# A change to a kernel

A Trainium2 kernel in raw Bass. Each change is traced through the code before it is run; then its result is given, and at the end why.

## The inputs

From the reference program:

~~~python
kernel_name = 'mk_xattn_ffn_d1_seqx_r8_0a059a'
~~~

The reference program's inputs, by name, type and shape:

~~~text
x: float32 [4, 256, 256]
ctx_1024: float32 [4, 256, 128]
L0_xattn_in_proj_w: float32 [256, 128]
L0_xattn_conv_w: float32 [256, 4]
L0_xattn_conv_b: float32 [256]
L0_xattn_x_proj_w: float32 [40, 256]
L0_xattn_dt_proj_w: float32 [256, 8]
L0_xattn_dt_proj_b: float32 [256]
L0_xattn_A_log: float32 [256, 16]
L0_xattn_D: float32 [256]
L0_ffn_Wg: float32 [256, 8]
L0_ffn_w1: float32 [8, 256, 1024]
L0_ffn_w2: float32 [8, 1024, 256]
~~~

## The kernel

This version passes the check below. Parts that the changes do not touch are left out, as marked.

~~~python
from contextlib import ExitStack
import numpy as np
import concourse.bass as bass
from concourse import mybir
F32 = mybir.dt.float32
F32R = mybir.dt.float32r
BF16 = mybir.dt.bfloat16
U32 = mybir.dt.uint32
ALU = mybir.AluOpType
ACT = mybir.ActivationFunctionType
AX = mybir.AxisListType
P = 128
B, L, DM = 4, 256, 256
DC = 128
DI, DS, TAPS, DR = 256, 16, 4, 8
EC = DI // P
T = B * L
TILES = T // P
HALVES = 2
HT = T // HALVES
HTILES = HT // P
HB = B // HALVES
NE, TOPK, DFF = 8, 2, 1024
CAP = (5 * T * TOPK // NE + 3) // 4
SLOTS = NE * CAP
ET = (CAP + P - 1) // P
EROWS = [min(P, CAP - t * P) for t in range(ET)]
FC = DFF // P
KC = DM // P
ROW = DM + 2
DROPPED = 8192.0
EPS = 1e-5
CB, DTB, DSK, ALOG, NCH = 0, 1, 2, 3, 3 + DS
CID, CTRI, CDST = 0, P, 2 * P
CIOTA = CDST + TILES
NCONST = CIOTA + NE
BC = 2 * DS
XPC = 3 * BC + DR
WP = 4
FP = FC // WP
RING = 4
SUMS = 2
AHEAD = RING + 1
PROJ, DELTA, ZTURN, TURN, LOGIT, COUNT = 4, 6, 9, 2, 4, 9
W1_LATER = 4
SILU = RING + 1
def halves(hb):
    return slice(hb * HT, (hb + 1) * HT)
def build(nc, x, ctx_t, inproj_t, xproj_t, dtproj_t, conv_w, chan, wg, w1, w2, consts, slot_numbers, sel,
          out):
    xe_dram = nc.dram_tensor("expert_rows", [SLOTS, ROW], F32, kind="Internal").ap()
    with ExitStack() as ctx:
        def alloc(stack, name, shape, dt=F32):
            return stack.enter_context(nc.sbuf_tensor(name, shape, dt))
        def sb(name, shape, dt=F32):
            return alloc(ctx, name, shape, dt)
        cst = sb("cst", [P, NCONST])
        ident = cst[:, CID:CID + P]
        ch = sb("ch", [P, EC, NCH])
        x1 = sb("x1", [P, TILES, DM])
        wgs = sb("wgs", [P, KC, NE])
        w1raw = sb("w1raw", [P, KC, DFF])
        w2raw = sb("w2raw", [P, FC, DM])
        w1hi = sb("w1hi", [P, KC, DFF], F32R)
        w1lo = sb("w1lo", [P, KC, DFF], F32R)
        anegs = sb("anegs", [P, EC, DS])
        diagd = sb("diagd", [P, EC, P])
        tri = sb("tri", [P, P], BF16)
        ones = sb("ones", [P, P], BF16)
        onesf = sb("onesf", [P, P])
        fill = sb("fill", [P, ROW])
        nhalf = sb("nhalf", [P, TILES])
        stats = sb("stats", [P, TILES, 6])
        mvz = sb("mvz", [P, TILES, 2])
        mvx = sb("mvx", [P, TILES, 2])
        vz = sb("vz", [P, TILES])
        rz = sb("rz", [P, TILES])
        nmz = sb("nmz", [P, TILES])
        vx = sb("vx", [P, TILES])
        rx = sb("rx", [P, TILES])
        nmx = sb("nmx", [P, TILES])
        lg = sb("lg", [P, TILES, NE])
        top = sb("top", [P, TILES, NE])
        etop = sb("etop", [P, TILES, NE])
        topi = sb("topi", [P, TILES, NE], U32)
        topf = sb("topf", [P, TILES, TOPK])
        rsum = sb("rsum", [P, TILES])
        oh = sb("oh", [P, TILES, TOPK, NE])
        ohc = sb("ohc", [P, TILES, TOPK, NE])
        cum = sb("cum", [P, HTILES, NE])
        multi = sb("multi", [P, TILES, NE], BF16)
        pos = sb("pos", [P, TILES, TOPK])
        slot = sb("slot", [P, TILES, TOPK])
        key = sb("key", [P, HTILES])
# ... lines 95 to 102 left out
        def sm(name, shape, dt=F32):
            return alloc(scan_mem, name, shape, dt)
# ... lines 105 to 117 left out
        spr = [sm(f"spr{i}", [P, EC, HT]) for i in range(HALVES)]
        bsb = [sm(f"bsb{i}", [P, HT]) for i in range(RING)]
        dbu = [sm(f"dbu{i}", [P, EC, HT]) for i in range(RING)]
        da = [sm(f"da{i}", [P, EC, HT]) for i in range(RING)]
        h = [sm(f"h{i}", [P, EC, HT]) for i in range(RING)]
        hc = [sm(f"hc{i}", [P, EC, HT]) for i in range(2)]
        inps = proj[:, 0:DI]
# ... lines 125 to 140 left out
        ps = ctx.enter_context(nc.psum_tensor("ps", [P, 8, HT], F32))
        y = ps[:, 0:2, :].rearrange("p b (t e) -> p (b t) e", e=DI)
        WORK, CBANK, BBANK = 2, 4, 6
        PBANK, DBANK = [BBANK, WORK], [WORK, WORK + 1, WORK + 1, WORK]
        s = {n: ctx.enter_context(nc.semaphore(n)) for n in (
# ... lines 146 to 163 left out
            sp.dma_start(wgs[:], wg).then_inc(s["small_in"], 16)
            sp.dma_start(sels[:], sel).then_inc(s["sel_in"], 16)
            sp.wait_ge(s["fill_made"], 1)
            sp.dma_start(xe_dram.rearrange("(t p) r -> p t r", p=P),
                         fill[:, None, :].to_broadcast([P, SLOTS // P, ROW])).then_inc(s["xe_filled"], 16)
            sp.wait_ge(s["delta_done"], EC * HALVES)
            sp.dma_start(w1raw[:], w1[0]).then_inc(s["w1_in"], 16)
            sp.wait_ge(s["zt_psum"], TILES // 2)
            sp.dma_start(w2raw[:], w2[0]).then_inc(s["w2_in"], 16)
            def rows_in(e):
                sp.dma_start(xe[:, 0:2, :], xe_dram[e * CAP:e * CAP + 2 * P].rearrange("(t p) r -> p t r", p=P)).then_inc(s["xe_in"], 16)
                sp.dma_start(xe[0:EROWS[2], 2, :], xe_dram[e * CAP + 2 * P:(e + 1) * CAP]).then_inc(s["xe_in"], 16)
            sp.dma_start(numbers[:], slot_numbers).then_inc(s["numbers_in"], 16)
            sp.wait_ge(s["scattered0"], 16 * HTILES * TOPK)
            rows_in(0)
            for hb in range(HALVES):
                sp.wait_ge(s["x1_done"], 2 * hb + 2)
                sp.dma_start(out[halves(hb)].rearrange("(t p) d -> p t d", p=P),
                             x1[:, hb * HTILES:(hb + 1) * HTILES, :]).then_inc(s["x1_out"], 16)
            for e in range(1, NE):
                if e == 1:
                    sp.wait_ge(s["scattered1"], 16 * HTILES * TOPK)
                    sp.dma_start(meta0[:, 0:2, :], xe_dram[0:2 * P, DM:ROW].rearrange("(t p) r -> p t r", p=P)
                                 ).then_inc(s["meta_in"], 16)
                    sp.dma_start(meta0[0:EROWS[2], 2, :], xe_dram[2 * P:CAP, DM:ROW]
                                 ).then_inc(s["meta_in"], 16)
                sp.wait_ge(s["xet_psum"], e - 1 + KC)
                if e > 1:
                    sp.wait_ge(s["meta_done"], 2 * e)
                rows_in(e)
                sp.wait_ge(s["w1hi_done"], WP * e)
                sp.wait_ge(s["w1lo_done"], WP * e)
                sp.wait_ge(s["h_psum"], FC * (e - 1) + W1_LATER)
                sp.dma_start(w1raw[:], w1[e]).then_inc(s["w1_in"], 16)
                sp.wait_ge(s["w2hi_done"], WP * e)
                sp.wait_ge(s["w2lo_done"], WP * e)
                sp.dma_start(w2raw[:], w2[e]).then_inc(s["w2_in"], 16)
            sp.wait_ge(s["x1_out"], 16 * HALVES)
            sp.wait_ge(s["res_out"], 16 * NE * ET)
        @block.gpsimd
        def _(pool):
            nc.gpsimd.memset(onesf[:], 1.0)
            nc.gpsimd.memset(ones[:], 1.0)
            nc.gpsimd.memset(nhalf[:], -0.5)
            nc.gpsimd.memset(fill[:, 0:DM + 1], 0.0)
            nc.gpsimd.memset(fill[:, DM + 1:ROW], DROPPED).then_inc(s["fill_made"], 1)
            pool.sem_inc(s["dbu_done"], RING + 2)
            pool.wait_ge(s["z_stats"], 1)
            pool.wait_ge(s["fill_made"], 1)
            nc.gpsimd.tensor_tensor(rz[:], vz[:], nhalf[:], ALU.pow).then_inc(s["z_rstd"], 1)
            def max_plus_exp(hb):
                for c in range(EC):
                    pool.wait_ge(s["sp_relu"], hb * EC + c + 1)
                    pool.wait_ge(s["sp_exp"], hb * EC + c + 1)
                    nc.gpsimd.tensor_tensor(spr[hb][:, c, :], spr[hb][:, c, :], spe[hb][:, c, :], ALU.add
                                            ).then_inc(s["sp_sum"], 1)
            def delta_u(hb, chunks):
                for c in chunks:
                    pool.wait_ge(s["delta_done"], EC * hb + c + 1)
                    nc.gpsimd.tensor_tensor(du[:, c, halves(hb)], delta[:, c, halves(hb)],
                                            u[:, c, halves(hb)], ALU.mult).then_inc(s["du_done"], 1)
            def step(hb, g, r):
                pool.wait_ge(s["b_done"], g + 1)
                pool.wait_ge(s["scan_done"], g + 1)
                nc.gpsimd.tensor_tensor(dbu[r][:], du[:, :, halves(hb)],
                                        bsb[r][:, None, :].to_broadcast([P, EC, HT]), ALU.mult
                                        ).then_inc(s["dbu_done"], 1)
            def steps(hb, lo, hi):
                with pool.Fori(lo, hi) as i:
                    for r in range(RING):
                        step(hb, RING * i + r, r)
            def row_rstd(hb):
                tiles = slice(hb * HTILES, (hb + 1) * HTILES)
                pool.wait_ge(s["ln_var"], hb + 1)
                nc.gpsimd.tensor_tensor(rx[:, tiles], vx[:, tiles], nhalf[:, tiles], ALU.pow
                                        ).then_inc(s["ln_rstd"], 1)
            def send(hb):
                pool.wait_ge(s["gates_done"], hb + 1)
                pool.wait_ge(s["slots_done"], hb + 1)
                for j in range(hb * HTILES, (hb + 1) * HTILES):
                    pool.wait_ge(s["xn_done"], j + 1)
                    for k in range(TOPK):
                        nc.gpsimd.indirect_dma_start(
                            xe_dram, bass.IndirectOffsetOnAxis(ap=sloti[:, j, k:k + 1], axis=0),
                            xrow[:, j, k, :], None, bounds_check=SLOTS - 1, oob_is_err=False
                        ).then_inc(s[f"scattered{hb}"], 16)
            max_plus_exp(0)
            delta_u(0, [0])
            pool.wait_ge(s["du_done"], EC)
            for g in range(2, RING):
                step(0, g, g)
            steps(0, 1, 3)
            max_plus_exp(1)
            steps(0, 3, 4)
            delta_u(1, range(EC))
            pool.wait_ge(s["du_done"], EC * HALVES)
            steps(1, 4, 6)
            row_rstd(0)
            steps(1, 6, 8)
            pool.wait_ge(s["xe_filled"], 16)
            send(0)
            row_rstd(1)
            pool.wait_ge(s["xe_in"], 32)
            send(1)
            def low_w2(e, m):
                fs = slice(m * FP, (m + 1) * FP)
                pool.wait_ge(s["w2hi_done"], WP * e + m + 1)
                nc.gpsimd.tensor_tensor(w2lo[:, fs, :], w2raw[:, fs, :], w2hi[:, fs, :].bitcast(F32),
                                        ALU.subtract).then_inc(s["w2lo_done"], 1)
            def fetch(e):
                pool.wait_ge(s["meta_done"], 2 * (e + 1))
                if e >= 1:
                    pool.wait_ge(s["res_out"], 16 * ET * e)
                for t in range(ET):
                    nc.gpsimd.indirect_dma_start(
                        so_far[0:EROWS[t], t, :], None, out,
                        bass.IndirectOffsetOnAxis(ap=dst[0:EROWS[t], e * ET + t, :], axis=0),
                        bounds_check=T - 1, oob_is_err=False).then_inc(s[f"so_far_in{t}"], 16)
            def send_results(e):
                for t in range(ET):
                    pool.wait_ge(s["r_done"], ET * e + t + 1)
                    nc.gpsimd.indirect_dma_start(
                        out, bass.IndirectOffsetOnAxis(ap=dst[0:EROWS[t], e * ET + t, :], axis=0),
                        eo[0:EROWS[t], t, :], None, bounds_check=T - 1, oob_is_err=False
                    ).then_inc(s["res_out"], 16)
            pool.wait_ge(s["xthi_done"], KC)
            nc.gpsimd.memset(so_far[:], 0.0).then_inc(s["so_far_set"], 1)
            pool.wait_ge(s["so_far_set"], 1)
            pool.wait_ge(s["x1_out"], 16 * HALVES)
            for e in range(NE):
                pool.wait_ge(s["w2_in"], 16 * (e + 1))
                for m in range(WP // 2 if e == NE - 1 else WP):
                    low_w2(e, m)
                    if m == WP // 2 - 1 and e >= 1:
                        send_results(e - 1)
                fetch(e)
            send_results(NE - 1)
        @block.scalar
        def _(act):
            act.dma_start(cwb, conv_w[None, :, :].to_broadcast([P, TAPS, DI])).then_inc(s["cw_in"], 16)
            act.dma_start(ch[:], chan).then_inc(s["ch_in"], 16)
            act.dma_start(xps[:], xproj_t).then_inc(s["small_in"], 16)
            def conv_silu(hb):
                for c in range(EC):
                    act.wait_ge(s["conv_psum"], hb * EC + c + 1)
                    nc.scalar.activation(u[:, c, halves(hb)], ps[:, WORK + c, :], ACT.Silu,
                                         bias=ch[:, c, CB:CB + 1]).then_inc(s["u_done"], 1)
            def parts(hb):
                act.wait_ge(s["xp_psum"], hb + 1)
                nc.scalar.activation(dtlo[3 * BC:3 * BC + DR, halves(hb)],
                                     ps[3 * BC:3 * BC + DR, PBANK[hb], :], ACT.Copy
                                     ).then_inc(s["dtlo_done"], 1)
                if hb:
                    act.wait_ge(s["stack_done"], hb)
                    nc.scalar.activation(rest[:], ps[0:3 * BC, PBANK[hb], :], ACT.Copy)
                nc.scalar.activation(stack[:, halves(hb)], ps[0:3 * BC, PBANK[hb], :], ACT.Copy
                                     ).then_inc(s["hi_done"], 1)
            def z_silu(tiles):
                for j in tiles:
                    ins = nc.scalar.activation(zs[:, j, :], xnat[:, j, :], ACT.Silu,
                                               bias=nmz[:, j:j + 1], scale=rz[:, j:j + 1])
                ins.then_inc(s["zs_done"], 1)
            def exps(hb, c):
                q = hb * EC + c
                v = ps[:, DBANK[q], :]
                act.wait_ge(s["dt_psum"], q + 1)
                nc.scalar.activation(spe[hb][:, c, :], v, ACT.Abs, bias=ch[:, c, DTB:DTB + 1]
                                     ).then_inc(s["sp_abs"], 1)
                if hb:
                    nc.scalar.activation(spr[hb][:, c, :], v, ACT.Relu, bias=ch[:, c, DTB:DTB + 1]
                                         ).then_inc(s["sp_relu"], 1)
                act.wait_ge(s["sp_abs"], q + 1)
                nc.scalar.activation(spe[hb][:, c, :], spe[hb][:, c, :], ACT.Exp, scale=-1.0
                                     ).then_inc(s["sp_exp"], 1)
            def logs(hb):
                for c in range(EC):
                    act.wait_ge(s["sp_exp"], hb * EC + c + 1)
                    nc.scalar.activation(spl[hb][:, c, :], spe[hb][:, c, :], ACT.Ln, bias=1.0
                                         ).then_inc(s["sp_ln"], 1)
# ... lines 343 to 351 left out
            def z_turned(m):
                act.wait_ge(s["zt_psum"], m + 1)
                nc.scalar.activation(zst[:, 2 * m:2 * m + 2, :],
                                     ps[:, WORK + m % 2, :].rearrange("p (j d) -> p j d", j=2), ACT.Copy
                                     ).then_inc(s["zt_done"], 1)
            def b_copy(g):
                act.wait_ge(s["b_psum"], g + 1)
                act.wait_ge(s["dbu_done"], g + 1)
                if RING <= g < RING + 2:
                    act.wait_ge(s["first_dbu"], g - RING + 1)
                nc.scalar.activation(bsb[g % RING][:], ps[:, BBANK + g % SUMS, :], ACT.Copy
                                     ).then_inc(s["b_done"], 1)
            copied = [0]
            def b_copies(last):
                while copied[0] <= min(last, HALVES * DS - 1):
                    b_copy(copied[0])
                    copied[0] += 1
            def decay(g):
                hb, n = g // DS, g % DS
                act.wait_ge(s["scan_done"], g + 1)
                for c in range(EC):
                    if n == 0:
                        act.wait_ge(s["delta_done"], EC * hb + c + 1)
                    nc.scalar.activation(
                        da[g % RING][:, c, :].rearrange("p (b l) -> p b l", b=HB)[:, :, 1:L],
                        delta[:, c, halves(hb)].rearrange("p (b l) -> p b l", b=HB)[:, :, 1:L],
                        ACT.Exp, scale=anegs[:, c, n:n + 1]).then_inc(s["da_done"], 1)
            def x1_turned(hb, m):
                act.wait_ge(s["xt_psum"], 2 * hb + m + 1)
                nc.scalar.activation(xnt[:, :, m * 2 * P:(m + 1) * 2 * P],
                                     ps[:, WORK + m, :].rearrange("p (c t) -> p c t", c=KC),
                                     ACT.Copy).then_inc(s["xt_done"], 1)
            def logits_out(hb, m):
                act.wait_ge(s["lg_psum"], 2 * hb + m + 1)
                nc.scalar.activation(lg[:, hb * HTILES + 2 * m:hb * HTILES + 2 * m + 2, :],
                                     ps[:, WORK + m, 0:2 * NE].rearrange("p (t e) -> p t e", e=NE),
                                     ACT.Copy).then_inc(s["lg_done"], 1)
            def counts_out(hb):
                act.wait_ge(s["pos_psum"], hb + 1)
                nc.scalar.activation(cum[:], ps[:, WORK, 0:HTILES * NE].rearrange("p (t e) -> p t e", e=NE),
                                     ACT.Copy).then_inc(s["pos_done"], 1)
            def normalise(j):
                act.wait_ge(s["ln_scale"], j // HTILES + 1)
                nc.scalar.activation(xrow[:, j, :, 0:DM],
                                     x1[:, j:j + 1, :].to_broadcast([P, TOPK, DM]), ACT.Identity,
                                     bias=nmx[:, j:j + 1], scale=rx[:, j:j + 1]).then_inc(s["xn_done"], 1)
            def top_exp(hb):
                act.wait_ge(s["top_sub"], hb + 1)
                tiles = slice(hb * HTILES, (hb + 1) * HTILES)
                nc.scalar.activation(etop[:, tiles, :], etop[:, tiles, :], ACT.Exp).then_inc(s["top_exp"], 1)
            def split_w1(e, m):
                cols = slice(m * FP * P, (m + 1) * FP * P)
                act.wait_ge(s["w1_in"], 16 * (e + 1))
                act.wait_ge(s["h_psum"], FC * e)
                nc.scalar.activation(w1hi[:, :, cols], w1raw[:, :, cols], ACT.Copy
                                     ).then_inc(s["w1hi_done"], 1)
            act.wait_ge(s["a_done"], 2)
            for g in range(HALVES * DS):
                if g == 0:
                    b_copies(0)
                decay(g)
                b_copies(g + 2)
                if g == HALVES * DS - 2:
                    z_silu(range(HTILES, TILES))
                if g == SILU:
                    conv_silu(1)
                    b_copies(g + 3)
                    z_silu(range(2, HTILES))
                    b_copies(g + 4)
                n = g - RING
                if n == PROJ:
                    parts(1)
                if n in (DELTA, DELTA + 1):
                    exps(1, n - DELTA)
                if n == DELTA + 1:
                    b_copies(g + 3)
                    logs(1)
                    b_copies(g + 4)
                if n in (ZTURN, ZTURN + 1):
                    z_turned(n - ZTURN)
                n -= DS
                if n in (TURN, TURN + 1):
                    x1_turned(0, n - TURN)
                if n in (LOGIT, LOGIT + 1):
                    logits_out(0, n - LOGIT)
                if n == COUNT:
                    counts_out(0)
                if LOGIT + 2 <= n < LOGIT + 2 + HTILES:
                    normalise(n - LOGIT - 2)
                if n == COUNT:
                    top_exp(0)
            for m in range(WP):
                split_w1(0, m)
            z_turned(2)
            z_turned(3)
            x1_turned(1, 0)
            x1_turned(1, 1)
            logits_out(1, 0)
            logits_out(1, 1)
            top_exp(1)
            counts_out(1)
            for j in range(HTILES, TILES):
                normalise(j)
            def split_w2(e, m):
                fs = slice(m * FP, (m + 1) * FP)
                act.wait_ge(s["w2_in"], 16 * (e + 1))
                act.wait_ge(s["o_psum"], e)
                nc.scalar.activation(w2hi[:, fs, :], w2raw[:, fs, :], ACT.Copy).then_inc(s["w2hi_done"], 1)
            def rows_hi(e):
                act.wait_ge(s["xet_psum"], e + KC)
                nc.scalar.activation(xthi[:, :, bass.ds(e * CAP, CAP)], ps[:, 6:8, 0:CAP], ACT.Copy
                                     ).then_inc(s["xthi_done"], 1)
            def hidden_hi(e, f):
                act.wait_ge(s["h_psum"], e * FC + f + 1)
                nc.scalar.activation(hthi[:, f, :], ps[:, f % 4, 0:CAP], ACT.Relu).then_inc(s["hthi_done"], 1)
            def expert(e, first, last):
# ... lines 468 to 475 left out
                if last:
                    for c in range(KC):
                        act.wait_ge(s["o_psum"], NE + c)
                        nc.scalar.activation(eot[:, c, :], ps[:, 4 + c, 0:CAP], ACT.Copy
                                             ).then_inc(s["o_done"], 1)
                else:
                    act.wait_ge(s["o_psum"], e + 1)
                    nc.scalar.activation(eot[:], ps[:, 4:6, 0:CAP], ACT.Copy).then_inc(s["o_done"], 1)
# ... lines 484 to 492 left out
        def _(pe):
            pe.sem_inc(s["ysum_done"], SUMS)
            pe.wait_ge(s["fill_made"], 1)
            def keep_clock(n, bank):
                for _ in range(n):
                    nc.tensor.matmul(ps[:, bank, 0:P], onesf[:], onesf[:], start=True, stop=True)
            keep_clock(11, BBANK + 1)
            def conv(hb, c):
                acc = ps[:, WORK + c, :].rearrange("p (b l) -> p b l", b=HB)
                src = ctxs[:, halves(hb)].rearrange("p (b l) -> p b l", b=HB)
                for k in range(TAPS):
                    ins = nc.tensor.matmul(acc[:, :, k:L], cwb[:, TAPS - 1 - k, c * P:(c + 1) * P],
                                           src[:, :, 0:L - k], start=(k == 0), stop=(k == TAPS - 1),
                                           skip_group_check=True)
                ins.then_inc(s["conv_psum"], 1)
            def x_proj(hb):
                pe.wait_ge(s["u_done"], EC * (hb + 1))
                for c in range(EC):
                    ins = nc.tensor.matmul(ps[0:XPC, PBANK[hb], :], xps[:, c, :], u[:, c, halves(hb)],
                                           start=(c == 0), stop=(c == EC - 1))
                ins.then_inc(s["xp_psum"], 1)
            def dt_proj(hb, c):
                pe.wait_ge(s["dtlo_done"], hb + 1)
                nc.tensor.matmul(ps[:, DBANK[hb * EC + c], :], dtps[3 * BC:3 * BC + DR, c * P:(c + 1) * P],
                                 dtlo[3 * BC:3 * BC + DR, halves(hb)], start=True, stop=True
                                 ).then_inc(s["dt_psum"], 1)
            def z_turn(m):
                for n in range(4):
                    j, c = 2 * m + n // 2, n % 2
                    ins = nc.tensor.transpose(
                        ps[:, WORK + m % 2, n * P:(n + 1) * P],
                        zs[:, (j // 2) * 2 + c, (j % 2) * P:(j % 2 + 1) * P], ident)
                ins.then_inc(s["zt_psum"], 1)
            def b_cast(hb, g, n, par):
                if not isinstance(g, int) or g >= SUMS:
                    pe.wait_ge(s["b_done"], g - SUMS + 1)
                nc.tensor.matmul(ps[:, BBANK + par, :], sels[:, bass.ds(n * P, P)], stack[:, halves(hb)],
                                 start=True, stop=True).then_inc(s["b_psum"], 1)
            def c_cast(hb, g, n, par):
                pe.wait_ge(s["mult_done"], RING + g - SUMS + 1)
                nc.tensor.matmul(ps[:, CBANK + par, :], sels[:, bass.ds((DS + n) * P, P)],
                                 stack[:, halves(hb)], start=True, stop=True).then_inc(s["c_psum"], 1)
            def add_state(g, par, tiles, last):
                pe.wait_ge(s["mult_done"], RING + g + 1)
                for t in tiles:
                    for c in range(EC):
                        ins = nc.tensor.matmul(y[:, t, c * P:(c + 1) * P], hc[par][:, c, t * P:(t + 1) * P],
                                               ident, start=False, stop=last, skip_group_check=True)
                return ins
            def state_sum(g, par, last=False):
                add_state(g, par, range(HTILES), last).then_inc(s["ysum_done"], 1)
            def turn_x1(hb, m):
                pe.wait_ge(s["x1_done"], 2 * hb + m + 1)
                for c in range(KC):
                    for t in range(2):
                        ins = nc.tensor.transpose(
                            ps[:, WORK + m, (2 * c + t) * P:(2 * c + t + 1) * P],
                            x1[:, hb * HTILES + 2 * m + t, c * P:(c + 1) * P], ident)
                ins.then_inc(s["xt_psum"], 1)
            def logits(hb, m):
                pe.wait_ge(s["wg_done"], 1)
                pe.wait_ge(s["xt_done"], 2 * hb + m + 1)
                for t in range(2):
                    for c in range(KC):
                        tile = 2 * m + t
                        ins = nc.tensor.matmul(ps[:, WORK + m, t * NE:(t + 1) * NE],
                                               xnt[:, c, tile * P:(tile + 1) * P], wgs[:, c, :],
                                               start=(t == 0 and c == 0), stop=(c == KC - 1),
                                               skip_group_check=True)
                ins.then_inc(s["lg_psum"], 1)
            def counts(hb):
                pe.wait_ge(s["multi_done"], hb + 1)
                before = ps[:, WORK, 0:HTILES * NE].rearrange("p (t e) -> p t e", e=NE)
                mh = multi[:, hb * HTILES:(hb + 1) * HTILES, :]
                last = nc.tensor.matmul(before, tri[:], mh, start=True, stop=False, skip_group_check=True)
                for t in range(1, HTILES):
                    last = nc.tensor.matmul(before[:, t:HTILES, :], ones[:], mh[:, 0:HTILES - t, :],
                                            start=False, stop=False, skip_group_check=True)
                for j in range(hb * HTILES):
                    last = nc.tensor.matmul(before, ones[:], multi[:, j:j + 1, :].to_broadcast([P, HTILES, NE]),
                                            start=False, stop=False, skip_group_check=True)
                last.then_inc(s["pos_psum"], 1)
            pe.wait_ge(s["ctx_in0"], 16)
            pe.wait_ge(s["cw_done"], 1)
            for c in range(EC):
                conv(0, c)
            pe.wait_ge(s["small_in"], 64)
            for c in range(KC):
                ins = nc.tensor.matmul(ps[:, 0, 0:NE], onesf[:], wgs[:, c, :], start=(c == 0),
                                       stop=(c == KC - 1))
            ins.then_inc(s["wg_psum"], 1)
            x_proj(0)
            for c in range(EC):
                dt_proj(0, c)
            def open_sums(hb):
                for t in range(HTILES):
                    for c in range(EC):
                        nc.tensor.matmul(y[:, t, c * P:(c + 1) * P],
                                         u[:, c, hb * HT + t * P:hb * HT + (t + 1) * P], diagd[:, c, :],
                                         start=(t % 2 == 0 and c == 0), stop=False, skip_group_check=True)
            def step(hb, n, par):
                g = hb * DS + n
                for cast, lead in ((c_cast, 1), (b_cast, AHEAD)):
                    if not isinstance(n, int) or n + lead < DS:
                        cast(hb, g + lead, n + lead, (par + lead) % SUMS)
                    elif hb + 1 < HALVES:
                        cast(hb + 1, g + lead, n + lead - DS, (par + lead) % SUMS)
                if not isinstance(n, int) or n > 0 or hb > 0:
                    if isinstance(n, int) and n == 0:
                        state_sum(g - 1, 1 - par, last=True)
                    else:
                        state_sum(g - 1, 1 - par)
            pe.wait_ge(s["sel_in"], 16)
            pe.wait_ge(s["stack_done"], 1)
            b_cast(0, 0, 0, 0)
            b_cast(0, 1, 1, 1)
            c_cast(0, 0, 0, 0)
            pe.wait_ge(s["ctx_in1"], 16)
            pe.wait_ge(s["sp_relu"], 1)
            conv(1, 0)
            b_cast(0, 2, 2, 0)
            pe.wait_ge(s["sp_relu"], EC)
            conv(1, 1)
            pe.wait_ge(s["a_done"], 2)
            pe.wait_ge(s["wg_done"], 1)
            open_sums(0)
            for n in range(3, AHEAD):
                b_cast(0, n, n, n % SUMS)
            for n in range(ZTURN):
                step(0, n, n % 2)
                if n == PROJ:
                    x_proj(1)
                if n in (DELTA, DELTA + 1):
                    if n == DELTA + 1:
                        pe.wait_ge(s["hi_done"], 2)
                    dt_proj(1, n - DELTA)
            pe.wait_ge(s["sp_relu"], EC * HALVES)
            pe.wait_ge(s["zs_done"], 2)
            for n in range(ZTURN, DS):
                if n + AHEAD == DS:
                    pe.wait_ge(s["stack_done"], 2)
                step(0, n, n % 2)
                if n in (ZTURN, ZTURN + 1):
                    z_turn(n - ZTURN)
            step(1, 0, 0)
            c_cast(1, DS + 2, 2, 0)
            b_cast(1, DS + 1 + AHEAD, 1 + AHEAD, (1 + AHEAD) % SUMS)
            pe.wait_ge(s["y_used"], 1)
            open_sums(1)
            state_sum(DS, 0)
            def route(n):
                if n in (TURN, TURN + 1):
                    pe.wait_ge(s["zt_done"], 2)
                    turn_x1(0, n - TURN)
                if n in (LOGIT, LOGIT + 1):
                    logits(0, n - LOGIT)
                if n == COUNT:
                    pe.wait_ge(s["lg_done"], 2)
                    counts(0)
            for n in range(2, 6):
                step(1, n, n % 2)
                route(n)
            with pe.Fori(3, 4) as i:
                for par in range(2):
                    step(1, 2 * i + par, par)
            for n in range(8, DS):
                step(1, n, n % 2)
                if n == COUNT:
                    route(n)
                if n == DS - 4:
                    pe.wait_ge(s["pos_done"], 1)
                    keep_clock(4, WORK)
                if n == DS - 3:
                    pe.wait_ge(s["zs_done"], 3)
                    z_turn(2)
                    z_turn(3)
            add_state(2 * DS - 1, 1, range(2), True).then_inc(s["y_half"], 1)
            add_state(2 * DS - 1, 1, range(2, HTILES), True).then_inc(s["ysum_done"], 1)
            pe.wait_ge(s["zt_done"], 4)
            keep_clock(3, WORK)
            turn_x1(1, 0)
            keep_clock(3, WORK + 1)
            turn_x1(1, 1)
            logits(1, 0)
            logits(1, 1)
            pe.wait_ge(s["b_done"], HALVES * DS)
            pe.wait_ge(s["xe_in"], 32)
            for c in range(KC):
                for t in range(ET):
                    nc.tensor.matmul(ps[:, 6 + c, t * P:t * P + EROWS[t]],
                                     xe[0:EROWS[t], t, c * P:(c + 1) * P],
                                     cst[0:EROWS[t], CID:CID + EROWS[t]], start=(t == 0), stop=False,
                                     skip_group_check=True)
            keep_clock(2, BBANK - 1)
            pe.wait_ge(s["lg_done"], 4)
            counts(1)
            keep_clock(8, BBANK - 1)
            pe.wait_ge(s["pos_done"], 2)
            def split_mm(out_, hi_a, lo_a, hi_b, lo_b, start, stop):
                nc.tensor.matmul(out_, hi_a, hi_b, start=start, stop=False)
                nc.tensor.matmul(out_, hi_a, lo_b, start=False, stop=False)
                return nc.tensor.matmul(out_, lo_a, hi_b, start=False, stop=stop)
            def turn_rows(e):
                pe.wait_ge(s["xe_in"], 32 * (e + 1))
                for c in range(KC):
                    for t in range(ET):
                        ins = nc.tensor.transpose(ps[:, 6 + c, t * P:t * P + EROWS[t]],
                                                  xe[0:EROWS[t], t, c * P:(c + 1) * P],
                                                  cst[0:EROWS[t], CID:CID + EROWS[t]])
                ins.then_inc(s["xet_psum"], 1)
            def turn_results(e, chunks=range(KC)):
                for t in range(ET):
                    for c in chunks:
                        ins = nc.tensor.transpose(
                            ps[0:EROWS[t], 6 + t // 2, (t % 2) * DM + c * P:(t % 2) * DM + (c + 1) * P],
                            eot[:, c, t * P:t * P + EROWS[t]], ident)
                return ins
            def expert(e, first, last):
                slots = bass.ds(e * CAP, CAP)
                def hidden_part(f, c):
                    fs = slice(f * P, (f + 1) * P)
                    return split_mm(ps[:, f % 4, 0:CAP], w1hi[:, c, fs], w1lo[:, c, fs],
                                    xthi[:, c, slots], xtlo[:, c, slots], c == 0, c == KC - 1)
                if first:
                    for c in range(KC):
                        pe.wait_ge(s["xthi_done"], c + 1)
                        pe.wait_ge(s["xtlo_done"], c + 1)
                        for f in range(4):
                            if c == 0 and f % FP == 0:
                                pe.wait_ge(s["w1lo_done"], f // FP + 1)
                            ins = hidden_part(f, c)
                            if c == KC - 1:
                                ins.then_inc(s["h_psum"], 1)
                else:
                    pe.wait_ge(s["xthi_done"], e + KC)
                    pe.wait_ge(s["xtlo_done"], e + KC)
                for f in range(4 if first else 0, FC):
                    if f % FP == 0:
                        pe.wait_ge(s["w1hi_done"], WP * e + f // FP + 1)
                        pe.wait_ge(s["w1lo_done"], WP * e + f // FP + 1)
                    if f >= 4:
                        pe.wait_ge(s["htlo_done"], e * FC + f - 3)
                    for c in range(KC):
                        ins = hidden_part(f, c)
                    ins.then_inc(s["h_psum"], 1)
                    if f == 1 and not first:
                        pe.wait_ge(s["o_done"], e)
# ... lines 740 to 743 left out
                def out_part(f, c):
                    cs = slice(c * P, (c + 1) * P)
                    return split_mm(ps[:, 4 + c, 0:CAP], w2hi[:, f, cs], w2lo[:, f, cs],
                                    hthi[:, f, :], htlo[:, f, :], f == 0, f == FC - 1)
                for c in range(KC if last else 1):
                    for f in range(FC):
                        if first and f == 4:
# ... lines 751 to 755 left out
                        if last:
                            ins = out_part(f, c)
                        else:
                            for cc in range(KC):
                                ins = out_part(f, cc)
# ... lines 761 to 779 left out
        def _(dve):
            linked = [0]
            def link(ins):
                linked[0] += 1
                ins.then_inc(s["dve_step"], 1)
                dve.wait_ge(s["dve_step"], linked[0])
            dve.wait_ge(s["inp_in"], 16)
            dve.wait_ge(s["cw_in"], 16)
            nc.vector.tensor_tensor(cwb, cwb, inps[:, None, :].to_broadcast([P, TAPS, DI]), ALU.mult
                                    ).then_inc(s["cw_done"], 1)
            dve.sem_inc(s["mult_done"], RING)
            for r in range(RING):
                nc.vector.memset(da[r][:].rearrange("p c (b l) -> p (c b) l", l=L)[:, :, 0:1], 0.0
                                 ).then_inc(s["scan_done"], 1)
# ... lines 794 to 808 left out
            def parts(hb):
                cols = halves(hb)
                dve.wait_ge(s["hi_done"], hb + 1)
                bc = rest[:] if hb else ps[0:3 * BC, PBANK[hb], :]
                link(nc.vector.tensor_tensor(rest[:], bc, stack[:, cols], ALU.subtract))
                nc.vector.tensor_copy(stack[BC:2 * BC, cols], rest[BC:2 * BC, :])
                link(nc.vector.tensor_copy(stack[2 * BC:3 * BC, cols], rest[2 * BC:3 * BC, :]))
                nc.vector.tensor_tensor(stack[2 * BC:3 * BC, cols], rest[2 * BC:3 * BC, :],
                                        stack[2 * BC:3 * BC, cols], ALU.subtract
                                        ).then_inc(s["stack_done"], 1)
            def softplus(hb):
                for c in range(EC):
                    dve.wait_ge(s["sp_exp"], hb * EC + c + 1)
                    ins = nc.vector.tensor_scalar(delta[:, c, halves(hb)], spe[hb][:, c, :], 1.0, -1.0,
                                                  ALU.add, ALU.add)
                link(ins)
                for c in range(EC):
                    d = delta[:, c, halves(hb)]
                    dve.wait_ge(s["sp_sum"], hb * EC + c + 1)
                    ins = nc.vector.tensor_tensor(d, spr[hb][:, c, :], d, ALU.subtract)
                link(ins)
                for c in range(EC):
                    d = delta[:, c, halves(hb)]
                    dve.wait_ge(s["sp_ln"], hb * EC + c + 1)
                    nc.vector.tensor_tensor(d, spl[hb][:, c, :], d, ALU.add).then_inc(s["delta_done"], 1)
# ... lines 834 to 849 left out
            def scan(g, r):
                dve.wait_ge(s["mult_done"], g + 1)
                dve.wait_ge(s["da_done"], EC * (g + 1))
                dve.wait_ge(s["dbu_done"], g + RING + 1)
                nc.vector.tensor_tensor_scan(h[r][:].rearrange("p c t -> p (c t)"),
                                             da[r][:].rearrange("p c t -> p (c t)"),
                                             dbu[r][:].rearrange("p c t -> p (c t)"), 0.0,
                                             ALU.mult, ALU.add).then_inc(s["scan_done"], 1)
            def mult(g, r):
                dve.wait_ge(s["scan_done"], g + RING + 1)
                dve.wait_ge(s["c_psum"], g + 1)
                dve.wait_ge(s["ysum_done"], g + 1)
                bank = CBANK + r % SUMS
                nc.vector.tensor_tensor(hc[r % SUMS][:], h[r][:],
                                        ps[:, bank:bank + 1, :].to_broadcast([P, EC, HT]),
                                        ALU.mult).then_inc(s["mult_done"], 1)
            def step(g, r):
                scan(g + 1, (r + 1) % RING)
                mult(g, r)
            def steps(lo, hi):
                with dve.Fori(lo, hi) as i:
                    for r in range(RING):
                        step(RING * i + r, r)
            def gate_y(hb, m):
                tiles = slice(hb * HTILES + 2 * m, hb * HTILES + 2 * m + 2)
                return nc.vector.tensor_tensor(x1[:, tiles, :], y[:, 2 * m:2 * m + 2, :], zst[:, tiles, :],
                                               ALU.mult)
            def add_x(hb, m):
                tiles = slice(hb * HTILES + 2 * m, hb * HTILES + 2 * m + 2)
                nc.vector.tensor_tensor(x1[:, tiles, :], x1[:, tiles, :], xnat[:, tiles, :], ALU.add
                                        ).then_inc(s["x1_done"], 1)
            def row_stats(hb, m):
                dve.wait_ge(s["x1_done"], 2 * hb + m + 1)
                for j in range(hb * HTILES + 2 * m, hb * HTILES + 2 * m + 2):
                    ins = nc.vector.bn_stats(stats[:, j, :], x1[:, j, :])
                return ins
            def variance(hb, ins):
                tiles = slice(hb * HTILES, (hb + 1) * HTILES)
                link(ins)
                for j in range(hb * HTILES, (hb + 1) * HTILES):
                    ins = nc.vector.bn_aggr(mvx[:, j, :], stats[:, j, :])
                link(ins)
                nc.vector.tensor_scalar(vx[:, tiles], mvx[:, tiles, 1], EPS, None, ALU.add
                                        ).then_inc(s["ln_var"], 1)
# ... lines 894 to 910 left out
                link(nc.vector.tensor_tensor(etop[:, tiles, :], top[:, tiles, :],
                                             top[:, tiles, 0:1].to_broadcast([P, HTILES, NE]),
                                             ALU.subtract))
                dve.wait_ge(s["ln_rstd"], hb + 1)
                nc.vector.tensor_tensor(etop[:, tiles, :], etop[:, tiles, :],
                                        rx[:, tiles, None].to_broadcast([P, HTILES, NE]), ALU.mult
                                        ).then_inc(s["top_sub"], 1)
                nc.vector.scalar_tensor_tensor(out=nmx[:, tiles], in0=mvx[:, tiles, 0], scalar=-1.0,
                                               in1=rx[:, tiles], op0=ALU.mult, op1=ALU.mult
                                               ).then_inc(s["ln_scale"], 1)
            def place(hb):
                tiles = slice(hb * HTILES, (hb + 1) * HTILES)
                dve.wait_ge(s["top_exp"], hb + 1)
                link(nc.vector.tensor_reduce(rsum[:, tiles], etop[:, tiles, :], AX.X, ALU.add))
                link(nc.vector.reciprocal(rsum[:, tiles], rsum[:, tiles]))
                nc.vector.tensor_tensor(xrow[:, tiles, :, DM], etop[:, tiles, 0:TOPK],
                                        rsum[:, tiles, None].to_broadcast([P, HTILES, TOPK]), ALU.mult
                                        ).then_inc(s["gates_done"], 1)
                dve.wait_ge(s["pos_done"], hb + 1)
                link(nc.vector.tensor_tensor(ohc[:, tiles, :, :], oh[:, tiles, :, :],
                                             cum[:, :, None, :].to_broadcast([P, HTILES, TOPK, NE]), ALU.mult))
                link(nc.vector.tensor_reduce(pos[:, tiles, :], ohc[:, tiles, :, :], AX.X, ALU.add))
                link(nc.vector.scalar_tensor_tensor(out=slot[:, tiles, :], in0=topf[:, tiles, :],
                                                    scalar=float(CAP), in1=pos[:, tiles, :],
                                                    op0=ALU.mult, op1=ALU.add))
                link(nc.vector.tensor_scalar(pos[:, tiles, :], pos[:, tiles, :], float(CAP), DROPPED,
                                             ALU.is_ge, ALU.mult))
                link(nc.vector.tensor_tensor(slot[:, tiles, :], slot[:, tiles, :], pos[:, tiles, :], ALU.add))
                nc.vector.tensor_copy(sloti[:, tiles, :], slot[:, tiles, :]).then_inc(s["slots_done"], 1)
            def low_w1(e, m):
                cols = slice(m * FP * P, (m + 1) * FP * P)
                dve.wait_ge(s["w1hi_done"], WP * e + m + 1)
                nc.vector.tensor_tensor(w1lo[:, :, cols], w1raw[:, :, cols], w1hi[:, :, cols].bitcast(F32),
                                        ALU.subtract).then_inc(s["w1lo_done"], 1)
            dve.wait_ge(s["delta_done"], EC)
            nc.vector.tensor_tensor(du[:, 1, halves(0)], delta[:, 1, halves(0)], u[:, 1, halves(0)],
                                    ALU.mult).then_inc(s["du_done"], 1)
            dve.wait_ge(s["du_done"], EC)
            for g in range(2):
                dve.wait_ge(s["b_done"], g + 1)
                nc.vector.tensor_tensor(dbu[g][:], du[:, :, halves(0)],
                                        bsb[g][:, None, :].to_broadcast([P, EC, HT]), ALU.mult
                                        ).then_inc(s["first_dbu"], 1)
                dve.wait_ge(s["first_dbu"], g + 1)
                scan(g, g)
            mult(0, 0)
            for r in range(1, RING):
                step(r, r)
            steps(1, 2)
            parts(1)
            steps(2, 3)
            softplus(1)
            steps(3, 4)
            step(DS, 0)
            dve.wait_ge(s["ysum_done"], DS + SUMS)
            dve.wait_ge(s["zt_done"], 2)
            gate_y(0, 0)
            gate_y(0, 1).then_inc(s["y_used"], 1)
            step(DS + 1, 1)
            dve.wait_ge(s["y_used"], 1)
            add_x(0, 0)
            add_x(0, 1)
            step(DS + 2, 2)
            row_stats(0, 0)
            variance(0, row_stats(0, 1))
            step(DS + 3, 3)
            steps(5, 6)
            choose(0)
            steps(6, 7)
            place(0)
            for r in range(RING - 1):
                step(2 * DS - RING + r, r)
            mult(2 * DS - 1, RING - 1)
            dve.wait_ge(s["zt_done"], 4)
            dve.wait_ge(s["y_half"], 1)
            gate_y(1, 0).then_inc(s["y_used"], 1)
            dve.wait_ge(s["ysum_done"], HALVES * DS + SUMS)
            gate_y(1, 1).then_inc(s["y_used"], 1)
            for m in range(2):
                dve.wait_ge(s["y_used"], m + 2)
                add_x(1, m)
            row_stats(1, 0)
            variance(1, row_stats(1, 1))
            choose(1)
            place(1)
            def metas(e, first):
                if first:
                    dve.wait_ge(s["meta_in"], 32)
                else:
                    dve.wait_ge(s["xe_in"], 32 * (e + 1))
                for t0, t1, rows in ((0, 2, P), (2, 3, EROWS[2])):
                    tiles = bass.ds(e * ET + t0, t1 - t0)
                    two = meta0[0:rows, t0:t1, :] if first else xe[0:rows, t0:t1, DM:ROW]
                    nc.vector.tensor_copy(gates[0:rows, tiles, :], two[:, :, 0:1])
                    nc.vector.tensor_copy(dst[0:rows, tiles, :], two[:, :, 1:2]
                                          ).then_inc(s["meta_done"], 1)
            def rows_lo(e):
                slots = bass.ds(e * CAP, CAP)
                dve.wait_ge(s["xthi_done"], e + KC)
                nc.vector.tensor_tensor(xtlo[:, :, slots], ps[:, 6:8, 0:CAP], xthi[:, :, slots].bitcast(F32),
                                        ALU.subtract).then_inc(s["xtlo_done"], 1)
            def hidden_lo(e, f):
                dve.wait_ge(s["hthi_done"], e * FC + f + 1)
                nc.vector.scalar_tensor_tensor(out=htlo[:, f, :], in0=ps[:, f % 4, 0:CAP], scalar=0.0,
                                               in1=hthi[:, f, :].bitcast(F32), op0=ALU.max,
                                               op1=ALU.subtract).then_inc(s["htlo_done"], 1)
            def gated_rows(e):
                dve.wait_ge(s["r_psum"], e + 1)
                for t in range(ET):
                    dve.wait_ge(s[f"so_far_in{t}"], 16 * (e + 1))
                    rows = slice(0, EROWS[t])
                    nc.vector.scalar_tensor_tensor(
                        out=eo[rows, t, :], in0=ps[rows, 6 + t // 2, (t % 2) * DM:(t % 2 + 1) * DM],
                        scalar=gates[rows, bass.ds(e * ET + t, 1), 0], in1=so_far[rows, t, :],
                        op0=ALU.mult, op1=ALU.add).then_inc(s["r_done"], 1)
# ... lines 1026 to 1061 left out
def kernel(x, ctx_1024, L0_xattn_in_proj_w, L0_xattn_conv_w, L0_xattn_conv_b, L0_xattn_x_proj_w,
# ... lines 1063 to 1067 left out
    def by_chunk(a):
        a = np.asarray(a)
        return a.reshape(a.shape[0] // P, P, -1).transpose(1, 0, 2)
# ... lines 1071 to 1099 left out
    for name, a in arrays.items():
        a = np.ascontiguousarray(a)
        feed["in_" + name] = a
        ins[name] = nc.dram_tensor("in_" + name, a.shape, mybir.dt.from_np(a.dtype), kind="ExternalInput").ap()
    out = nc.dram_tensor("out", [T, DM], F32, kind="ExternalOutput").ap()
# ... lines 1105 to 1108 left out
~~~

## The check

Each version is built for the chip and then run in the instruction-level simulator with its race detector on. The run must end, and the outputs must be finite and agree with the reference within bounds. A version can fail by a data race, a semaphore race, a deadlock, NaN or inf, wrong values, a read of memory that it has not written, or a refusal by the build. The simulator fills memory that was never written with NaN and refuses most reads of bytes that still belong to an earlier tile.

## Change 1, to the kernel above

~~~diff
--- before.py
+++ after.py
@@ -41,7 +41,7 @@
 RING = 4
 SUMS = 2
 AHEAD = RING + 1
-PROJ, DELTA, ZTURN, TURN, LOGIT, COUNT = 4, 6, 9, 2, 4, 9
+PROJ, DELTA, ZTURN, TURN, LOGIT, COUNT = 4, 7, 9, 2, 4, 9
 W1_LATER = 4
 SILU = RING + 1
 def halves(hb):
@@ -211,8 +211,8 @@
             pool.wait_ge(s["z_stats"], 1)
             pool.wait_ge(s["fill_made"], 1)
             nc.gpsimd.tensor_tensor(rz[:], vz[:], nhalf[:], ALU.pow).then_inc(s["z_rstd"], 1)
-            def max_plus_exp(hb):
-                for c in range(EC):
+            def max_plus_exp(hb, chunks):
+                for c in chunks:
                     pool.wait_ge(s["sp_relu"], hb * EC + c + 1)
                     pool.wait_ge(s["sp_exp"], hb * EC + c + 1)
                     nc.gpsimd.tensor_tensor(spr[hb][:, c, :], spr[hb][:, c, :], spe[hb][:, c, :], ALU.add
@@ -247,14 +247,16 @@
                             xe_dram, bass.IndirectOffsetOnAxis(ap=sloti[:, j, k:k + 1], axis=0),
                             xrow[:, j, k, :], None, bounds_check=SLOTS - 1, oob_is_err=False
                         ).then_inc(s[f"scattered{hb}"], 16)
-            max_plus_exp(0)
+            max_plus_exp(0, range(EC))
             delta_u(0, [0])
             pool.wait_ge(s["du_done"], EC)
             for g in range(2, RING):
                 step(0, g, g)
             steps(0, 1, 3)
-            max_plus_exp(1)
-            steps(0, 3, 4)
+            for g in range(3 * RING, DS):
+                step(0, g, g % RING)
+                if g - 3 * RING < EC:
+                    max_plus_exp(1, [g - 3 * RING])
             delta_u(1, range(EC))
             pool.wait_ge(s["du_done"], EC * HALVES)
             steps(1, 4, 6)
@@ -410,7 +412,7 @@
                 if g == 0:
                     b_copies(0)
                 decay(g)
-                b_copies(g + 2)
+                b_copies(g + (1 if g == 1 else 2))
                 if g == HALVES * DS - 2:
                     z_silu(range(HTILES, TILES))
                 if g == SILU:
@@ -615,8 +617,9 @@
             conv(1, 1)
             pe.wait_ge(s["a_done"], 2)
             pe.wait_ge(s["wg_done"], 1)
+            b_cast(0, 3, 3, 1)
             open_sums(0)
-            for n in range(3, AHEAD):
+            for n in range(4, AHEAD):
                 b_cast(0, n, n, n % SUMS)
             for n in range(ZTURN):
                 step(0, n, n % 2)
@@ -958,8 +961,11 @@
                 step(r, r)
             steps(1, 2)
             parts(1)
-            steps(2, 3)
+            for g in range(2 * RING, 11):
+                step(g, g % RING)
             softplus(1)
+            for g in range(11, 3 * RING):
+                step(g, g % RING)
             steps(3, 4)
             step(DS, 0)
             dve.wait_ge(s["ysum_done"], DS + SUMS)
~~~

### Trace

1. The hunks, in order.
 - `DELTA` 6 → 7. It moves `exps(1, ·)`, `logs(1)` and two extra `b_copies` on Scalar, and `dt_proj(1, ·)` and the `hi_done` wait on TensorE. It touches PSUM banks 2 and 3, `dt_psum`, `sp_abs`, `sp_relu`, `sp_exp`, `sp_ln`.
 - `max_plus_exp` takes `chunks` (`spr`, `spe`, `sp_sum`).
 - Pool steps 12..15 are unrolled, with chunk 0 after step 12 and chunk 1 after step 13.
 - Scalar calls `b_copies(g + 1)` at g = 1 (`bsb`, `b_done`).
 - TensorE issues `b_cast(0, 3, 3, 1)` before `open_sums(0)` (bank 7); the later loop starts at 4.
 - Vector runs `softplus(1)` after step 10 instead of after step 11.

2. The early cast of 3. `b_cast` waits `b_done >= 3 - SUMS + 1 = 2`. Scalar at g = 0 runs `b_copies(0)`, `decay(0)`, `b_copies(2)`, so copies 0, 1, 2 are made. They need `b_psum` 1, 2, 3, and casts 0, 1, 2 all precede cast 3 on TensorE. Cast 3 writes bank 6 + 1 = 7, whose previous reader is copy 1, covered by `b_done >= 2`. Parity 1 equals 3 % 2, and the counts of `b_psum` are unchanged. This hunk is ordered.

3. Scalar at g = 1. `b_copies(2)` finds `copied[0] = 3` and does nothing. At g = 2, `b_copies(4)` makes copies 3 and 4. Copy 3 needs `b_psum` 4 and `dbu_done >= 4`, which the initial `RING + 2 = 6` meets. Copy 4 needs `first_dbu >= 1`; Vector supplies it after `b_done >= 1`. `decay(2)` needs `scan_done >= 3`, met by the four memsets. Cast 4 on TensorE needs `b_done >= 3`, already made at g = 0. No cycle at the start.

4. Pool. `dbu_done` after step g is g + 5, as before. Step 12 needs `b_done >= 13` and `scan_done >= 13`; chunk 0 then needs `sp_relu >= 3` and `sp_exp >= 3`. Step 13 needs `b_done >= 14` and `scan_done >= 14`. Vector before `softplus(1)` has issued scans up to 11, giving 4 + 12 = 16, so those scan waits are not blocked by the softplus itself. Slots are 12 % 4 = 0 through 3, the same as `steps(0, 3, 4)`.

5. `DELTA = 7` on TensorE. In `for n in range(ZTURN)`, n runs 0..8. `DELTA` = 7 gives `dt_proj(1, 0)` after step 7; `DELTA + 1` = 8 gives the `hi_done >= 2` wait and `dt_proj(1, 1)` after step 8. Both still fall inside the loop. `DBANK[2]` is bank 3 and `DBANK[3]` is bank 2; bank 2 held the projection, whose last Scalar read increments `hi_done`, and Vector's `parts(1)` reads `rest` instead. `parts(1)` on Scalar stays at g = 8. So both dt projections can be issued.

6. After that loop TensorE meets `pe.wait_ge(s["sp_relu"], EC * HALVES)`, that is `sp_relu >= 4`, before step 9. Which casts exist at that point? Casts 0, 1, 2, then 3, then 4. Then `step(0, n)` casts n + `AHEAD` = n + 5: step 0 casts 5, step 4 casts 9, step 8 casts 13. In total that is casts 0..13, so `b_psum` = 14. Cast 14 belongs to step 9, behind the wait.

7. Who brings `sp_relu` to 4? In half 1 it is `exps(1, 1)`: `if hb: ... ACT.Relu ... .then_inc(s["sp_relu"], 1)`. Scalar reaches it where `n == DELTA + 1`, n = g − 4, so g = 12. The body order at g = 12 is `decay(12)`, `b_copies(14)`, then `exps(1, 1)`. `decay(12)` needs `scan_done >= 13`, met by scan 8.

8. Is copy 14 perhaps already made by g = 12? `b_copies` went to 2 at g = 0, to 4 at g = 2, to 5 and 6 at g = 3 and 4, and to 7, 8, 9 at g = 5 (the `SILU` extras). Then g = 6 and 7 add nothing, g = 8 makes 10, g = 9 makes 11, g = 10 makes 12, g = 11 makes 13. At g = 12, `copied[0] = 14`, so `b_copy(14)` is emitted and waits `b_psum >= 15`.

9. The wait chain therefore closes on itself. Scalar at g = 12 waits `b_psum >= 15`, which only cast 14 in TensorE's step 9 gives. TensorE before step 9 waits `sp_relu >= 4`, which Scalar gives only after that copy. Both streams run in program order; TensorE's reorder window, as the Trainium skill's TensorE page states, only pulls weight loads ahead of matmuls, so it does not bring the cast ahead of the unmet semaphore wait.

10. Does another count open it? The old value put `exps(1, 1)` at g = 11 behind `b_copies(13)`, needing `b_psum >= 14`, exactly the 14 casts of steps up to 8. The constant had no slack, and the change spends one more. An initial offset on `b_psum` in an unprinted line would let `b_copy(0)` pass before its cast, which the `g + 1` numbering of `b_copy` argues against. Half 0's two `sp_relu` counts are numbered 1 and 2, since Pool waits `hb * EC + c + 1`, so the fourth belongs to chunk 1 of half 1.

11. The rest stops in sympathy. Vector's `mult(10)` needs `c_psum >= 11`, and cast 10 of C is in TensorE's step 9 (`lead` 1). Vector thus waits inside step 10, before `softplus(1)`. Pool gets past step 12 and chunk 0 (`sp_exp` reaches 3 at g = 11), may perform step 13, then waits `sp_relu >= 4`. None of them can raise `b_psum` or `sp_relu`.

12. The remaining order of `softplus(1)` was also looked at. It would need `sp_sum` 4 from Pool after step 13, which needs scan 9 only, and `sp_ln` 4 after copy 15, needing cast 15 from TensorE's step 10 with `mult_done >= 14`. That is `mult(9)`, already done, so this hunk adds no second cycle.

13. Weighing: the early cast, the Pool split and the softplus move are ordered. The shift of `DELTA` with the `sp_relu` wait left before step 9 makes a cycle between Scalar and TensorE that holds on every schedule, with no earlier race found. The forecast is a deadlock in the first half's scan, at copy 14.

Verdict before the run: it deadlocks (chance of passing: 3 in 100).

### Result

The version deadlocked.

~~~text
DeadlockException: Deadlock detected!
simulate(): machine quiescent with 5 timeline(s) still parked — deadlock:
  Core 0: PE waits for ACT, ACT waits for PE.
  The program has branches, so an instruction said to be still to come may never run.
  Core 0: PE is stuck at I-1282 (EventSemaphore, just before kernel.py:535): sp_relu (Sem131) is 3 and must be >= 4. ACT I-748 (Activation, kernel.py:335) would add 1, but comes 3 instructions after I-744, where ACT is stuck.
  Core 0: ACT is stuck at I-744 (EventSemaphore, just before kernel.py:364): b_psum (Sem138) is 14 and must be >= 15. PE I-1285 (Matmult, kernel.py:531) would add 1, but comes 2 instructions after I-1282, where PE is stuck; 17 more instructions would add to it.
  Core 0: SP is stuck at I-63 (DMACopy, kernel.py:170): delta_done (Sem134) is 2 and must be >= 4. DVE I-2419 (TensorTensor, kernel.py:836) would add 1, but comes 8 instructions after I-2406, where DVE is stuck; 1 more instruction would add to it.
  Core 0: PL is stuck at I-220 (EventSemaphore, just before kernel.py:218): sp_relu (Sem131) is 3 and must be >= 4. ACT I-748 (Activation, kernel.py:335) would add 1, but comes 3 instructions after I-744, where ACT is stuck.
  Core 0: DVE is stuck at I-2406 (EventSemaphore, just before kernel.py:866): c_psum (Sem141) is 10 and must be >= 11. PE I-1283 (Matmult, kernel.py:535) would add 1, but comes 1 instruction after I-1282, where PE is stuck; 21 more instructions would add to it.
~~~

## Trying a fix

Step 9 found this cycle: PE at I-1282 has `sp_relu` 3 of 4, ACT at I-744 has `b_psum` 14 of 15. Cast 14 must come before that wait, which guards only banks 2 and 3 for `z_turn`; so it belongs after step 9.

~~~diff
--- before.py
+++ after.py
@@ -630,5 +630,4 @@
                         pe.wait_ge(s["hi_done"], 2)
                     dt_proj(1, n - DELTA)
-            pe.wait_ge(s["sp_relu"], EC * HALVES)
             pe.wait_ge(s["zs_done"], 2)
             for n in range(ZTURN, DS):
@@ -637,4 +636,5 @@
                 step(0, n, n % 2)
                 if n in (ZTURN, ZTURN + 1):
+                    pe.wait_ge(s["sp_relu"], EC * HALVES)
                     z_turn(n - ZTURN)
             step(1, 0, 0)
~~~

Step 9 now issues cast 14 and C cast 10 first, so ACT passes copy 14 and reaches the fourth `sp_relu`. Step 9 writes none of banks 2 and 3, and `z_turn` still waits for their readers. Copy 15 needs step 10 after `mult(9)`; copy 16 needs step 11 after `mult(10)`, before `softplus(1)`. Left-out aliases of `spe`, `spl` or `delta` remain the main risk, but a pass is likely. Chance of passing: 88 in 100.

The patched version passed the check.

The run confirms that the cycle is gone; the patched version was not run on a chip. The patch cures the fault and keeps every hunk, `DELTA` = 7 included; no run tested a hunk alone. The wait now stands before both `z_turn` calls, and the second is already met. The new place leaves no spare cast: step 9 brings the casts to 15, just what copy 14 needs.

## Why change 1 failed

The deciding rule comes from the code: each stream stops at its own unmet wait, and each increment lies behind the other's. Before the change, `exps(1, 1)` came at g = 11 behind copy 13, which the casts of steps 0 to 8 just covered; a delay of one trip was enough to close the cycle. This was not run on a chip, but it would hang there as well: the Trainium skill's page on debugging hangs lists an unsatisfiable set of semaphore waits as a cause.

The trace in hindsight. The trace's cause was right; steps 6 to 9 decided it, and step 11 foresaw where Vector and Pool would stop.

Step 12 is false in "which needs scan 9 only": Pool's step 13 also waits `b_done` >= 14, that is copy 13, and its chunk 1 needs `sp_relu` and `sp_exp` at 4. The conclusion there is unharmed: copy 13 is made at g = 11, and the counts of 4 come from `exps(1, 1)`, which Scalar runs before the `logs(1)` that `softplus(1)` waits for anyway.

Step 10 left open an unprinted initial offset on `b_psum`; the reported value equals the cast count, so there is none. The early cast, the split of Pool's steps and the earlier `softplus(1)`, judged ordered, all stay in the patched version, which passed with them together. No second fault showed.

To carry over. When a schedule constant delays work on one engine by a trip, list the copies or waits that engine now meets first, and count whether the partner engine can supply them before its own wait on the delayed work.
